# A change to a kernel

A Trainium2 kernel in raw Bass. Each change is traced through the code before it is run; then its result is given, and at the end why.

## The inputs

From the reference program:

~~~python
kernel_name = 'mk_gnn_preln_d2_gnn_r32_39b532'
~~~

The reference program's inputs, by name, type and shape:

~~~text
x: float32 [50000, 256]
src: int32 [25000]
dst: int32 [25000]
edge_attr_10: float32 [25000, 10]
edge_attr_4: float32 [25000, 4]
L0_gnn_w_00_0: float32 [64, 64]
L0_gnn_w_11_0: float32 [64, 64]
L0_gnn_w_01_1: float32 [64, 64]
L0_gnn_w_10_1: float32 [64, 64]
L0_gnn_fc_w1: float32 [10, 64]
L0_gnn_fc_w2: float32 [64, 1]
L1_gnn_W: float32 [8, 256, 32]
L1_gnn_a: float32 [8, 64]
~~~

## The kernel

This version passes the check below. Parts that the changes do not touch are left out, as marked.

~~~python
from contextlib import ExitStack
import numpy as np
import concourse.bass as bass
from concourse import mybir
P = 128
NODES, EDGES, FEAT = 50000, 25000, 256
MUL = 64
HEADS, HID = 8, 32
HIDDEN = 64
TILES = -(-EDGES // P)
EPAD = TILES * P
G = 4
NG = TILES // G
HALF = TILES // 2
GE = G * P
UW = 4 * P
HW = HID + 1
FW = HEADS * HW
# ... lines 19 to 21 left out
TINY = 1.0e-30
SLOPE = 0.2
LEN_IN = 10
# ... lines 25 to 28 left out
D = 5
DK = 4
R3 = 3
# ... lines 32 to 38 stand in the diff
BATCH = 3
BATCHES = -(-NG // BATCH)
KEEP = G * FEAT + GE
LAG = 3 * G
CHUNKS = (NG + 1) // 2
LEN_COLS = -(-CHUNKS // 4) * GE
COPY_ROWS = 500
COPY_RUN = 5
COPY_SLOTS = 2
COPIES = NODES // COPY_ROWS
COPY_ROUNDS = COPIES // COPY_SLOTS
assert TILES % G == 0 and COPY_ROWS % COPY_RUN == 0 and COPIES * COPY_ROWS == NODES and 2 * Q * Q == EPAD
W_SCALE = float(1.0 / np.sqrt(2.0 * MUL) * 1.679177 / np.sqrt(64.0) / np.sqrt(16.0))
W_SCALE_11 = float(W_SCALE / np.sqrt(3.0))
RADIAL_SCALE = float(1.0 / np.sqrt(10.0))
# ... lines 54 to 58 left out
def wait_past(eng, sem, value):
    if value > 0:
        eng.wait_ge(sem, value)
# ... lines 62 to 64 left out
def there(g):
    return 0 <= g < NG
def edges_of(g):
    return slice(g * GE, (g + 1) * GE)
def turns_of(slot, depth):
    return len(range(slot, NG, depth))
def by_edge(table, g):
# ... lines 72 to 77 stand in the diff
    act.add_instruction(mybir.InstLoadActFuncSet(name=nc.get_next_instruction_name(), act_func_set_id=EXP_LN_SET, ins=[], outs=[]))
class Shared:
    pass
def load_lens(eng, sh, lens, done):
    by_group = lens.rearrange("r (g e) -> r g e", e=GE)
    for h in range(2):
        for b in range(4):
            groups = by_group[:, h * CHUNKS + b:min((h + 1) * CHUNKS, NG):4]
            into = sh.lens[32 * b + h * LEN_IN:32 * b + (h + 1) * LEN_IN].rearrange("r (k e) -> r k e", e=GE)
            eng.dma_start(into[:, 0:groups.shape[1]], groups).then_inc(done, 16)
def load_rows(eng, sh, padded, done):
    for k in range(3):
        eng.dma_start(sh.seen[:, k], padded[k:k + EPAD].rearrange("(h q p) -> q h p", h=2, p=P)).then_inc(done, 16)
# ... lines 91 to 103 left out
def order_edges(nc, io, sh):
    PARTS = 4
    PART = EPAD // PARTS
    with ExitStack() as ctx:
# ... lines 108 to 139 left out
        ctx.enter_context(nc.allow_non_contiguous_dma(reason="single columns of the records, where edges are unsorted"))
# ... lines 141 to 237 left out
        def _(dve):
            steps = [0]
            def chain(ins):
                steps[0] += 1
                ins.then_inc(dve_step, 1)
                dve.wait_ge(dve_step, steps[0])
# ... lines 244 to 289 left out
        self.shift = sb("shift", [P, depth, G])
# ... lines 291 to 294 left out
        self.rstd = sb("rstd", [P, kept, G])
# ... lines 296 to 303 left out
def statistics(dve, ln, g, rows, mean_read):
    q = g % ln.depth
    for u in range(G):
        last = dve.bn_stats(ln.parts[:, q, u], rows[:, u])
# ... lines 308 to 311 left out
    for u in range(G):
        last = dve.bn_aggr(ln.mean_var[:, q, u], ln.parts[:, q, u])
# ... lines 314 to 319 left out
def guess_inverse_std(act, ln, g, eps):
    q = g % ln.depth
    act.wait_ge(ln.mean_done, g + 1)
    wait_past(act, ln.guess_ready, g)
    act.activation(ln.log_var[:], ln.mean_var[:, q, :, 1], ACT.Ln, bias=eps[:]).then_inc(ln.log_done, 1)
    act.wait_ge(ln.log_done, g + 1)
    wait_past(act, ln.rstd_ready, g - ln.depth + 1)
    act.activation(ln.guess[:, q], ln.log_var[:], ACT.Exp, scale=-0.5).then_inc(ln.guess_ready, 1)
def inverse_std(dve, ln, g):
# ... lines 329 to 331 left out
    dve.scalar_tensor_tensor(ln.factor[:], ln.mean_var[:, q, :, 1], EPS, ln.guess[:, q], ALU.add, ALU.mult).then_inc(ln.newton_step, 1)
# ... lines 333 to 335 left out
    dve.scalar_tensor_tensor(ln.rstd[:, g % ln.kept], ln.factor[:], 1.5, ln.guess[:, q], ALU.add, ALU.mult).then_inc(ln.rstd_ready, 1)
def shift_by_mean(dve, ln, g):
    q = g % ln.depth
    dve.wait_ge(ln.rstd_ready, g + 1)
    dve.scalar_tensor_tensor(ln.shift[:, q], ln.mean_var[:, q, :, 0], -1.0, ln.rstd[:, g % ln.kept], ALU.mult, ALU.mult).then_inc(ln.shift_ready, 1)
def layers(nc, io, sh):
    with ExitStack() as ctx, ExitStack() as early:
        def tensor(stack, name, shape, dt=F32):
            return stack.enter_context(nc.sbuf_tensor(name, shape, dt))
        sem = lambda name: ctx.enter_context(nc.semaphore(name))
        sems = lambda name, n: [sem(f"{name}{s}") for s in range(n)]
        ps = sh.psum
        rows = tensor(ctx, "rows", [P, D, G, FEAT])
        keep = tensor(ctx, "keep", [P, D, KEEP])
# ... lines 350 to 357 stand in the diff
        scaled = tensor(ctx, "scaled", [P, G, 4])
        starts = tensor(ctx, "starts", [Q, 2])
        delta = tensor(ctx, "delta", [Q, 2, Q + 1])
        rank = tensor(ctx, "rank", [P, Q])
        matched = tensor(ctx, "matched", [P, G, Q])
# ... lines 363 to 365 left out
        rstd_less = tensor(ctx, "rstd_less", [P, TILES])
        scale = tensor(ctx, "scale", [P, TILES])
        src_next = tensor(ctx, "src_next", [P, TILES])
# ... lines 369 to 380 stand in the diff
                                          for k in range(4)]
        src_f = tensor(early, "src_f", [HALF, 2, P])
        group_f = tensor(early, "group_f", [1, NG])
        masks = tensor(early, "masks", [HALF, 2, 2, P])
        ends = tensor(early, "ends", [HALF, 2, P])
        continued = tensor(early, "continued", [HALF, 2, 1])
        carried = tensor(early, "carried", [HALF, 2, P])
        same_cols = tensor(early, "same_cols", [P, TILES])
        wprod = tensor(early, "wprod", [P, HEADS, HID])
        early.close()
        run_max = tensor(ctx, "run_max", [P, R3, GE])
# ... lines 392 to 403 left out
        node_rows = tensor(ctx, "node_rows", [P, 1, FEAT])
        node_turned = tensor(ctx, "node_turned", [P, 2, P])
# ... lines 406 to 408 left out
        hidden_done = sem("hidden_done")
# ... lines 410 to 420 left out
        zh_kept = sems("zh_kept", 2)
# ... lines 422 to 425 left out
        sum_done = sem("sum_done")
        sum_out = sem("sum_out")
        msg_done = sem("msg_done")
        msg_out = sem("msg_out")
        z_done = sem("z_done")
        zturn_done = sem("zturn_done")
# ... lines 432 to 434 left out
        ranks_ready = sem("ranks_ready")
# ... lines 436 to 439 left out
        found_step = sem("found_step")
        from_ready = sem("from_ready")
        scale_ready = sem("scale_ready")
        node_in = sem("node_in")
        node_looked_up = sem("node_looked_up")
        node_found = sem("node_found")
        node_turn_done = sem("node_turn_done")
        node_turn_out = sem("node_turn_out")
# ... lines 448 to 473 left out
        def _(sp):
            def copy(k):
                slot = k % COPY_SLOTS
                wait_past(sp, sh.copied[slot], 16 * (k // COPY_SLOTS))
                some = slice(k * COPY_ROWS, (k + 1) * COPY_ROWS)
                sp.dma_start(io.nodes[some].rearrange("(a b) c -> a (b c)", b=COPY_RUN),
                             io.x[some].rearrange("(a b) c -> a (b c)", b=COPY_RUN)).then_inc(sh.copied[slot], 16)
            def load_masks(j):
                q = j % R3
                wait_past(sp, run_max_done, j - R3 + 1)
                sp.dma_start(scan_mask[:, q], io.masks[:, edges_of(j)].partition_broadcast(SK)).then_inc(masks_in[q], 16)
            def load_kept(j):
                slot = j % D
                if j < D:
                    sp.wait_ge(stored[slot], 16 * turns_of(slot, D))
                    sp.wait_ge(normz.relu_done, NG * G)
# ... lines 490 to 494 left out
            def keep_rows(g):
                sp.wait_ge(norm0.relu_done, (g + 1) * G)
                sp.dma_start(by_edge(io.h_rows, g), rows[:, g % D]).then_inc(rows_kept[g % D], 16)
            def keep_target(g):
                sp.wait_ge(z_done, g + 1)
                sp.wait_ge(prod_ready, g + 1)
# ... lines 501 to 513 stand in the diff
                    sp.wait_ge(msg_done, NG * G)
                else:
                    sp.wait_ge(total_done, (b - 1) * BATCH * G)
                sp.dma_start(sh.from_prev[P - 1:P, b % 2, 0:groups * GE],
                             io.carried[b * BATCH * GE:(b * BATCH + groups) * GE].unsqueeze(0)).then_inc(carried_in[b % 2], 16)
            sp.wait_ge(rows_made, 1)
            sp.dma_start(io.carried.rearrange("(h q p) -> q h p", h=2, p=P), carried[:]).then_inc(rows_stored, 16)
# ... lines 521 to 531 stand in the diff
                if there(g - 5):
# ... lines 533 to 553 stand in the diff
                    load_masks(j + 2)
        @block.gpsimd
        def _(pool):
# ... lines 557 to 561 left out
            def scatter(g, u):
                t = g * G + u
                pool.indirect_dma_start(io.nodes, bass.IndirectOffsetOnAxis(ap=sh.end_rows[:, t:t + 1], axis=0),
                                        target[g % D][:, u], None, bounds_check=bound, oob_is_err=False).then_inc(out_scattered[g % D], 16)
# ... lines 566 to 571 left out
            for g in range(NG):
# ... lines 573 to 575 left out
                if g >= D:
                    wait_past(pool, stored[g % D], 16 * (g // D))
                    wait_past(pool, normz.relu_done, (g - D + 1) * G)
                for u in range(G):
                    gather(target, io.x, sh.own_rows, g, u, own_in)
                    if there(g + 4):
# ... lines 582 to 585 left out
            for slot in range(2):
                pool.wait_ge(zh_kept[slot], 16 * turns_of(slot, 2))
            for g in range(4):
                pool.wait_ge(from_ready, g + 1)
                for u in range(G):
                    gather(by_slot, io.h_rows, from_rows, g, u, rows_in)
                if g == 0:
# ... lines 593 to 606 stand in the diff
                            pool.wait_ge(result_ready, 2 * (j - 4) + u // 2 + 1)
                        scatter(j - 4, u)
# ... lines 609 to 611 left out
        def _(dve):
            done = [0]
            def chain(ins):
                done[0] += 1
                ins.then_inc(dve_step, 1)
                dve.wait_ge(dve_step, done[0])
# ... lines 618 to 651 left out
            def ranks():
# ... lines 653 to 655 left out
                last, value = prod[0:Q, 1, 0:2, 0:2 * Q], prod[0:Q, 1, 2:4, 0:2 * Q]
# ... lines 657 to 675 left out
            def products(g):
# ... lines 677 to 705 left out
            def targets(g):
                slot = g % D
                dve.wait_ge(msg_out, (g + 1) * G)
                dve.wait_ge(own_in[slot], 16 * G * (g // D + 1))
                dve.tensor_tensor(target[slot], target[slot], msg[:, g % 2], ALU.add).then_inc(z_done, 1)
                dve.wait_ge(z_done, g + 1)
                statistics(dve, normz, g, target[slot], normz.shift_ready)
            def target_bias(g):
                wait_past(dve, normz.relu_done, (g - R3 + 1) * G)
                inverse_std(dve, normz, g)
                shift_by_mean(dve, normz, g)
            def scores_out(g):
                dve.wait_ge(scored, (g + 1) * G)
                dve.tensor_tensor(sh.scores[:, NB + g * G:NB + (g + 1) * G],
                                  ps[:, 6 + g % 2, 0:G * HEADS].rearrange("p (u h) -> p u h", u=G),
                                  sh.not_end[:, g * G:(g + 1) * G].unsqueeze(2).broadcast_to([P, G, HEADS]), ALU.add).then_inc(score_out, 1)
            def source_stats(g):
                slot = g % D
                dve.wait_ge(rows_in[slot], 16 * G * (g // D + 1))
                statistics(dve, norm0, g, rows[:, slot], norm0.rstd_ready)
                minus_mean(dve, norm0, g)
            def mark_steps(n, cols):
                q = n % 3
                dve.wait_ge(src_row_in[q], 16 * (n // 3 + 1))
                wait_past(dve, looked_up, n - 1)
                for h in range(2):
                    last = dve.tensor_scalar(steps[:, n % 2, h, 0:cols], src_row[:, q, 0:cols], starts[:, h:h + 1], None, ALU.is_ge)
                last.then_inc(steps_ready, 1)
            def find_rows(j, bank):
                some = slice(j * G, (j + 1) * G)
# ... lines 736 to 741 stand in the diff
                                                    accum_out=place_in[:, u:u + 1])
                last.then_inc(matches_done, 1)
                dve.wait_ge(matches_done, j + 1)
                wait_past(dve, from_ready, j)
                dve.tensor_tensor(found_at[:], by_tile[:, :, Q], place_in[:], ALU.add).then_inc(found_step, 1)
                dve.scalar_tensor_tensor(missed[:], place_in[:], 0.0, rstd_less[:, some], ALU.is_equal, ALU.mult).then_inc(found_step, 1)
                dve.wait_ge(found_step, j * 2 + 1)
                dve.tensor_tensor(from_rows[:, some], found_at[:], sh.edge[:, some], ALU.max).then_inc(from_ready, 1)
                dve.wait_ge(found_step, j * 2 + 2)
# ... lines 751 to 758 stand in the diff
            def maxima(j):
                q = j % R3
                dve.wait_ge(scores_in, j + 1)
                dve.wait_ge(masks_in[q], 16 * (j // R3 + 1))
                if j == 0:
                    before = -BIG
                else:
                    dve.wait_ge(run_max_done, j)
                    before = run_max[0:HEADS, (j - 1) % R3, GE - 1:GE]
                dve.tensor_tensor_scan(ps[0:HEADS, 6], scan_mask[0:HEADS, q, 0], ps[0:HEADS, 6], before,
                                       ALU.add, ALU.max).then_inc(max_done, 1)
# ... lines 770 to 773 left out
                dve.tensor_tensor_scan(run_max[0:SK, q, ::-1], scan_mask[:, q, 1, ::-1], ps[0:SK, 6, ::-1],
                                       sh.after[:, j:j + 1], ALU.add, ALU.max).then_inc(run_max_done, 1)
# ... lines 776 to 795 left out
            def rescale(j):
                dve.wait_ge(total_out, j * G)
                dve.tensor_tensor(carry[:], weighted[:, j % 2, G, :, HID:HW].broadcast_to([P, HEADS, HW]),
                                  total[:, (j - 1) % R3, G - 1], ALU.mult).then_inc(carry_ready, 1)
            def quotients(j):
# ... lines 801 to 803 left out
                dve.reciprocal(inv[:], total[:, j % R3, :, :, HID]).then_inc(result_step, 1)
                dve.wait_ge(result_step, j * 3 + 1)
                for h in range(2):
                    two = slice(2 * h, 2 * h + 2)
                    dve.tensor_tensor(shared_out[:, two].rearrange("p g (h d) -> p g h d", h=HEADS), total[:, j % R3, two, :, 0:HID],
                                      inv[:, two].unsqueeze(3).broadcast_to([P, 2, HEADS, HID]), ALU.mult).then_inc(result_step, 1)
                dve.wait_ge(kept_in[slot], 16 * (j // D + 1))
                for h in range(2):
                    two = slice(2 * h, 2 * h + 2)
                    dve.wait_ge(result_step, j * 3 + 2 + h)
                    dve.tensor_tensor(target[slot][:, two], target[slot][:, two], shared_out[:, two], ALU.add).then_inc(result_ready, 1)
            columns()
            row_marks()
            source_stats(0)
            source_stats(1)
# ... lines 819 to 825 stand in the diff
                    target_bias(g - 3)
                if there(g + 2):
                    source_stats(g + 2)
                if there(g - 2):
# ... lines 830 to 850 stand in the diff
            dve.tensor_copy(sh.after[S2:SK, 0:NG - 1], ps[S2:SK, 7, 1:NG]).then_inc(next_ready, 1)
            for j in range(NG + 3):
                if there(j - 1):
                    logits(j - 1)
                if there(j):
# ... lines 856 to 866 stand in the diff
        @block.tensor
        def _(pe):
            def hidden_chunk(c):
                b, k = c % 4, c // 4
                both = c + CHUNKS < NG
                some = slice(32 * b, 32 * b + (2 if both else 1) * LEN_IN)
                n = (2 if both else 1) * HIDDEN
                wait_past(pe, hidden_done, c - 3)
                pe.matmul(ps[0:n, c % 4], sh.fc1[some, 0:n], sh.lens[some, k * GE:(k + 1) * GE],
                          start=True, stop=True).then_inc(hidden_in, 1)
            def factors(c):
                both = c + CHUNKS < NG
                n = (2 if both else 1) * HIDDEN
                h = 2 if both else 1
                pe.wait_ge(hidden_done, c + 1)
                wait_past(pe, factor_out, c)
                if c >= 2:
# ... lines 884 to 890 stand in the diff
                if u == 0:
                    pe.wait_ge(prod_ready, g + 1)
                wait_past(pe, sum_out, k - 1)
                for c in range(UW // P):
                    last = pe.matmul(ps[:, u % 2, tile_cols(c)], prod[:, g % 2, u, tile_cols(c)],
                                     sel[g % D][:, u], start=(c == 0), stop=True, skip_group_check=True)
                last.then_inc(sum_done, 1)
            def messages(g, u):
                k = g * G + u
                out = ps[:, 4 + u % 2, 0:FEAT]
                vec = out[:, MUL:FEAT].rearrange("p (o m) -> p m o", m=3)
                pe.wait_ge(sum_out, k + 1)
                wait_past(pe, msg_out, k - 1)
                if k == 1:
                    pe.wait_ge(factor_out, 2)
                if u == 3:
                    pe.wait_ge(factor_out, min(g + 3, CHUNKS))
                pe.matmul(out[:, 0:MUL], summed[:, u % 2, tile_cols(0)], sh.w_a[:], start=True, stop=False, skip_group_check=True)
                for m in range(3):
                    last = pe.matmul(vec[:, m], summed[:, u % 2, tile_cols(1 + m)], sh.w_b[:], start=False, stop=(k == 0), skip_group_check=True)
                if k:
                    b = g // BATCH
                    if u == 0 and g % BATCH == 0 or k == 1:
                        pe.wait_ge(carried_in[b % 2], 16 * (b // 2 + 1))
                    pe.wait_ge(msg_out, k)
                    before = msg[:, g % 2, u - 1] if u else msg[:, (g + 1) % 2, G - 1]
                    at = g % BATCH * GE + u * P
                    last = pe.matmul(out, sh.from_prev[:, b % 2, at:at + P], before, start=False, stop=True, skip_group_check=True)
                last.then_inc(msg_done, 1)
            def turn_target(k):
# ... lines 921 to 927 stand in the diff
                pe.wait_ge(zturn_out, k + 1)
                if u == 0:
                    wait_past(pe, score_out, g - 1)
                for c in range(2):
                    last = pe.matmul(ps[:, 6 + g % 2, u * HEADS:(u + 1) * HEADS], zturned[:, k % R3, c], sh.w_dst[:, c, S2:SK],
                                     start=(c == 0), stop=(c == 1))
                last.then_inc(scored, 1)
# ... lines 935 to 942 stand in the diff
                        last = pe.matmul(ps[0:w, bank, u * (Q + 1):(u + 1) * (Q + 1)], steps[:, n % 2, h, u * P:u * P + w],
                                         delta[:, h], start=(h == 0), stop=(h == 1))
                if (tiles[-1] + 1) * P >= cols:
                    last.then_inc(looked_up, 1)
# ... lines 947 to 949 left out
            for c in range(CHUNKS):
                hidden_chunk(c)
                if c == 9:
                    pe.wait_ge(sh.made, 7)
                    pe.wait_ge(ends_made, 1)
                    for h in range(2):
                        last = pe.transpose(ps[:, 6, h * HALF:(h + 1) * HALF], ends[:, h], sh.ident[0:HALF, 0:HALF])
                    last.then_inc(ends_turned, 1)
                if c in (12, 13):
                    factors(c - 12)
# ... lines 960 to 993 stand in the diff
                pe.wait_ge(score_out, NG)
                for c in range(2):
                    last = pe.matmul(ps[0:SK, 7, 0:NG], sh.w_dst[:, c], node_turned[:, c, 0:NG], start=(c == 0), stop=(c == 1))
                last.then_inc(node_scored, 1)
            def turn(j, u):
# ... lines 999 to 1001 left out
                for c in range(2):
                    last = pe.transpose(ps[:, u % 2, tile_cols(c)], rows[:, j % D, u, tile_cols(c)], sh.ident[:])
                last.then_inc(turn_done, 1)
            def project(j, u):
# ... lines 1006 to 1008 left out
                for c in range(2):
                    last = pe.matmul(ps[:, 2 + u % 2, 0:FW], turned[:, u % 2, c], sh.w_c[:, c].rearrange("p h d -> p (h d)"),
                                     start=(c == 0), stop=(c == 1))
                last.then_inc(wh_done, 1)
            def place_scores(j):
                pe.wait_ge(run_max_done, j)
                for u in range(G):
                    t = j * G + u
                    last = pe.transpose(ps[0:SK, 6, tile_cols(u)], sh.scores[:, t:t + NB + 1].rearrange("p t h -> p (t h)"), sh.ident[:])
            def turn_score(j, u):
                pe.wait_ge(wh_out, j * G + u + 1)
                last = pe.transpose(ps[0:HEADS, 6, tile_cols(u)], wh[:, j % R3, u, :, HID], sh.ident[:])
                if u == G - 1:
                    last.then_inc(scores_in, 1)
            def turn_maxima(j):
# ... lines 1024 to 1030 left out
                for k, block in enumerate(blocks):
                    last = pe.transpose(ps[:, 7, k * SK:(k + 1) * SK], block, sh.ident[0:SK, 0:SK])
# ... lines 1033 to 1044 left out
            def add_carried(j, u):
# ... lines 1046 to 1057 left out
                at = j % BATCH * GE + u * P
                pe.matmul(ps[:, 4 + u % 2, 0:FW], sh.from_prev[:, b % 2, at:at + P], before,
                          start=False, stop=True).then_inc(total_done, 1)
            def group(j):
# ... lines 1062 to 1067 left out
                for u in range(G):
# ... lines 1069 to 1073 left out
                    if u == 2 and looks:
                        wait_past(pe, tops_out, j)
                        pe.wait_ge(next_ready, 1)
                        look_up(nth_lookup(j + AHEAD), GE, 7, range(0, 2))
                    if u == 3 and looks:
                        look_up(nth_lookup(j + AHEAD), GE, 7, range(2, G))
                    if sums:
                        add_carried(j - 2, u)
                if turns:
# ... lines 1083 to 1085 left out
                    place_scores(j + 1)
                    turn_score(j + 1, 0)
# ... lines 1088 to 1098 stand in the diff
                    turn(0, u + 1)
                project(0, u)
                if u == 0:
                    turn_nodes()
                if u == 1:
                    score_nodes()
# ... lines 1105 to 1110 stand in the diff
        def _(act):
# ... lines 1112 to 1118 stand in the diff
                act.activation(sh.factors[:, 0:h, c].rearrange("p h u -> p u h"),
                               ps[:, 5, FEAT:FEAT + 2 * G].rearrange("p (u h) -> p u h", h=2)[:, :, 0:h], ACT.Copy).then_inc(factor_out, 1)
            def sums_out(g, u):
                k = g * G + u
                act.wait_ge(sum_done, k + 1)
                wait_past(act, msg_done, k - 1)
                act.activation(summed[:, u % 2], ps[:, u % 2], ACT.Copy).then_inc(sum_out, 1)
            def message_out(g, u):
                if u == 0:
                    wait_past(act, z_done, g - 1)
                act.wait_ge(msg_done, g * G + u + 1)
                act.activation(msg[:, g % 2, u], ps[:, 4 + u % 2, 0:FEAT], ACT.Copy).then_inc(msg_out, 1)
            def target_relu(k):
# ... lines 1132 to 1140 stand in the diff
                act.wait_ge(zturn_done, k + 1)
                act.activation(zturned[:, k % R3], ps[:, 2 + k % 2, 0:FEAT].rearrange("p (c e) -> p c e", c=2),
                               ACT.Copy).then_inc(zturn_out, 1)
            def source_relu(g, u):
                if u == 0:
                    act.wait_ge(norm0.shift_ready, g + 1)
                act.activation(rows[:, g % D, u], rows[:, g % D, u], ACT.Relu,
                               bias=norm0.shift[:, g % D, u:u + 1]).then_inc(norm0.relu_done, 1)
            def load_carried(b):
                groups = min(BATCH, NG - b * BATCH)
                wait_past(act, msg_done, (b - 1) * BATCH * G)
                act.dma_start(sh.from_prev[P - 1:P, b % 2, 0:groups * GE],
                              io.carried[b * BATCH * GE:(b * BATCH + groups) * GE].unsqueeze(0)).then_inc(carried_in[b % 2], 16)
# ... lines 1154 to 1161 left out
            guess_inverse_std(act, norm0, 0, sh.eps)
            for c in range(14, CHUNKS):
# ... lines 1164 to 1167 left out
            guess_inverse_std(act, norm0, 1, sh.eps)
            act.wait_ge(rows_stored, 64)
# ... lines 1170 to 1198 stand in the diff
                wait_past(act, wh_done, k - 1)
                act.activation(turned[:, u % 2].rearrange("p c e -> p (c e)"), ps[:, u % 2, 0:2 * P], ACT.Copy).then_inc(turn_out, 1)
            def projected(j, u):
                if u == 0:
                    act.wait_ge(scale_ready, j + 1)
                    wait_past(act, weighted_ready, 2 * (j - R3 + 1))
                    wait_past(act, scores_in, j - R3 + 1)
                act.wait_ge(wh_done, j * G + u + 1)
                act.activation(wh[:, j % R3, u].rearrange("p h d -> p (h d)"), ps[:, 2 + u % 2, 0:FW], ACT.Copy,
                               scale=scale[:, j * G + u:j * G + u + 1]).then_inc(wh_out, 1)
            def totals_out(j, u):
                if u == 0:
                    wait_past(act, result_ready, 2 * (j - R3 + 1))
                act.wait_ge(total_done, j * G + u + 1)
                act.activation(total[:, j % R3, u].rearrange("p h d -> p (h d)"), ps[:, 4 + u % 2, 0:FW], ACT.Copy,
                               bias=TINY).then_inc(total_out, 1)
# ... lines 1215 to 1241 left out
            for u in range(G):
                if u == 0:
                    rows_out(0, 0)
                if u < G - 1:
                    rows_out(0, u + 1)
# ... lines 1247 to 1253 stand in the diff
          ("src_cols", (P, TILES), I32), ("own_cols", (P, TILES), I32), ("nxt_cols", (P, TILES), I32),
          ("attr", (P, TILES, 4), F32),
          ("lens", (P, LEN_COLS), F32), ("attr_rows", (EPAD, 4), F32), ("lens_rows", (EPAD, LEN_IN), F32), ("w_a", (P, MUL), F32), ("w_b", (P, MUL), F32),
          ("fc_w1", (P, 2 * HIDDEN), F32), ("fc_w2", (P, 2), F32), ("w_c", (P, 2, HEADS, HW), F32),
          ("a", (P, HEADS, 2 * HID), F32))
def build(nc):
    io, sh = Shared(), Shared()
    (io.x, io.src, io.dst, io.src_cols, io.own_cols, io.nxt_cols, io.attr, io.lens, io.attr_rows, io.lens_rows, io.w_a, io.w_b,
     io.fc_w1, io.fc_w2, io.w_c, io.a) = [nc.dram_tensor(name, shape, dt, kind="ExternalInput").ap() for name, shape, dt in INPUTS]
    io.nodes = nc.dram_tensor("nodes", (NODES, FEAT), F32, kind="ExternalOutput").ap()
    work = lambda name, shape, dt=F32: nc.dram_tensor(name, shape, dt, kind="Internal").ap()
    io.h_rows = work("h_rows", (2 * EPAD, FEAT))
    io.keep = work("kept_rows", (NG, P, KEEP))
    io.masks = work("mask_rows", (2, EPAD))
    io.carried = work("carried_rows", (EPAD,))
    io.src_rows = work("src_rows", (EPAD + NG,))
    io.table = work("edge_table", (EPAD, RECORD), I32)
    io.dst_w = work("dst_work", (EPAD + 2,), I32)
    io.lens_w = work("lens_work", (LEN_IN, EPAD))
    with ExitStack() as ctx:
        sb = lambda name, shape, dt=F32: ctx.enter_context(nc.sbuf_tensor(name, shape, dt))
        sem = lambda name: ctx.enter_context(nc.semaphore(name))
        sh.psum = ctx.enter_context(nc.psum_tensor("psum", [P, 8, 512], F32))
        sh.copied = [sem(f"nodes_copied{s}") for s in range(COPY_SLOTS)]
        sh.rows_seen = sem("rows_seen")
        sh.cols_in = sem("cols_in")
        sh.ranked_in = sem("ranked_in")
        sh.nodes_seen = sem("nodes_seen")
        sh.attr_in = sem("attr_in")
        sh.lens_in = sem("lens_in")
        sh.fc_in = sem("fc_in")
        sh.weights_in = sem("weights_in")
        sh.made = sem("made")
        sh.cleared = sem("cleared")
        sh.iota_i = sb("iota_i", [P, P], I32)
        sh.iota = sb("iota", [P, P])
        sh.place_i = sb("place_i", [HALF, 2, P], I32)
        sh.ident = sb("ident", [P, P])
        sh.seen = sb("seen", [HALF, 3, 2, P], I32)
        sh.src_seen = sb("src_seen", [HALF, 2, P], I32)
        sh.group_row = sb("group_row", [1, NG], I32)
        sh.group_node = sb("group_node", [NG, 1], I32)
        sh.edge = sb("edge", [P, TILES], I32)
        sh.rank_i = sb("rank_i", [P, Q], I32)
        sh.src_cols = sb("src_cols_sb", [P, TILES], I32)
        sh.own_cols = sb("own_cols_sb", [P, TILES], I32)
        sh.nxt_cols = sb("nxt_cols_sb", [P, TILES], I32)
        sh.own_rows = sb("own_rows", [P, TILES], I32)
        sh.end_rows = sb("end_rows", [P, TILES], I32)
        sh.end_cols = sb("end_cols", [P, TILES])
        sh.attr = sb("attr_sb", [P, TILES, 4])
        sh.factors = sb("factors", [P, 2, CHUNKS, G])
        sh.lens = sb("lens_sb", [P, LEN_COLS])
        sh.fc1 = sb("fc1", [P, 2 * HIDDEN])
        sh.fc2 = sb("fc2", [P, 2])
        sh.w_a = sb("w_a_sb", [P, MUL])
        sh.w_b = sb("w_b_sb", [P, MUL])
        sh.w_c = sb("w_c_sb", [P, 2, HEADS, HW])
        sh.w_dst = sb("w_dst_sb", [P, 2, SK])
        sh.a_all = sb("a_all", [P, HEADS, 2 * HID])
        sh.from_prev = sb("from_prev", [P, 2, BATCH * GE])
        sh.after = sb("after", [SK, NG])
        sh.eps = sb("eps", [P, 1])
        sh.not_end = sb("not_end", [P, TILES])
        sh.scores = sb("scores", [P, NB + TILES, HEADS])
        sh.ranked = (sh.scores[0:Q, 2 * NB:2 * NB + Q].rearrange("p t h -> p (t h)").bitcast(I32)
                     .rearrange("q (a k h e) -> q a k h e", a=2, k=2, h=2))
        order_edges(nc, io, sh)
        layers(nc, io, sh)
def layout(x, src, dst, edge_attr_10, edge_attr_4, L0_gnn_w_00_0, L0_gnn_w_11_0, L0_gnn_w_01_1, L0_gnn_w_10_1,
# ... lines 1324 to 1329 left out
    lens = np.zeros((P, LEN_COLS), lens_rows.dtype)
    fc_w1 = np.zeros((P, 2 * HIDDEN), L0_gnn_fc_w1.dtype)
    fc_w2 = np.zeros((P, 2), L0_gnn_fc_w2.dtype)
    for c in range(CHUNKS):
        for h in range(2):
            g = h * CHUNKS + c
            if g < NG:
                at = 32 * (c % 4) + h * LEN_IN
# ... lines 1338 to 1370 left out
~~~

## The check

Each version is built for the chip and then run in the instruction-level simulator with its race detector on. The run must end, and the outputs must be finite and agree with the reference within bounds. A version can fail by a data race, a semaphore race, a deadlock, NaN or inf, wrong values, a read of memory that it has not written, or a refusal by the build. The simulator fills memory that was never written with NaN and refuses most reads of bytes that still belong to an earlier tile.

## Change 1, to the kernel above

~~~diff
--- before.py
+++ after.py
@@ -32,7 +32,8 @@
 Q = 112
 RANKED = float(1 << 16)
 AHEAD = 6
-NODE_ROW = AHEAD
+NODE_ROW = 2
+LATE_COPIES = 8
 S2 = 32
 SK = S2 + HEADS
 NB = SK // HEADS - 1
@@ -72,6 +73,8 @@
     return table[edges_of(g)].rearrange("(u p) f -> p u f", p=P)
 def nth_lookup(j):
     return j if j < NODE_ROW else j + 1
+def group_looked_up(n):
+    return n if n < NODE_ROW else n - 1
 def tile_cols(u):
     return slice(u * P, (u + 1) * P)
 def load_exp_and_ln(nc, act):
@@ -350,8 +353,9 @@
         target = [keep[:, s, 0:G * FEAT].rearrange("p (u f) -> p u f", u=G) for s in range(D)]
         sel = [keep[:, s, G * FEAT:KEEP].rearrange("p (u e) -> p u e", u=G) for s in range(D)]
         msg = sh.lens[:, 0:2 * G * FEAT].rearrange("p (q u f) -> p q u f", q=2, u=G)
-        steps = sh.lens[0:Q, 0:4 * GE].rearrange("p (b h e) -> p b h e", b=2, h=2)
         src_row = sh.lens[0:Q, 4 * GE:7 * GE].rearrange("p (b e) -> p b e", b=3)
+        lent = tensor(ctx, "lent", [P, 2, 2, GE])
+        steps = lent[0:Q]
         norm0 = Norm(ctx, nc, "norm0", D, NG)
         normz = Norm(ctx, nc, "normz", R3, R3)
         radial = tensor(ctx, "radial", [P, G])
@@ -369,12 +373,14 @@
         from_rows = tensor(ctx, "from_rows", [P, TILES], I32)
         node_next = tensor(ctx, "node_next", [NG, 1])
         node_at = tensor(ctx, "node_at", [NG, 1], I32)
-        hidden = tensor(early, "hidden", [P, CHUNKS, GE])
+        more_hidden = tensor(early, "hidden", [P, CHUNKS - 4, GE])
+        hidden_of = lambda c: lent[:, c // 2, c % 2] if c < 4 else more_hidden[:, c - 4]
         by_part = tensor(early, "by_part", [P, G, MUL, 3])
         prod = tensor(early, "prod", [P, 2, G, UW])
         summed = tensor(early, "summed", [P, 2, UW])
         zh = tensor(early, "zh", [P, 2, G, FEAT])
         zturned = tensor(early, "zturned", [P, R3, 2, P])
+        zh_of = lambda g: zh[:, g % 2] if g < NG - 2 else prod[:, 1, :, (NG - 1 - g) * FEAT:(NG - g) * FEAT]
         spare = prod[0:HALF, 0].rearrange("p u c -> p (u c)")
         seen_f = spare[:, 0:6 * P].rearrange("p (k h e) -> p k h e", k=3, h=2)
         is_first, is_last, place, work = [spare[:, (6 + 2 * k) * P:(8 + 2 * k) * P].rearrange("p (h e) -> p h e", h=2)
@@ -501,13 +507,16 @@
                 sp.dma_start(io.keep[g], keep[:, g % D]).then_inc(stored[g % D], 16)
             def keep_normed(g):
                 sp.wait_ge(normz.relu_done, (g + 1) * G)
-                sp.dma_start(by_edge(io.h_rows, NG + g), zh[:, g % 2]).then_inc(zh_kept[g % 2], 16)
+                sp.dma_start(by_edge(io.h_rows, NG + g), zh_of(g)).then_inc(zh_kept[g % 2], 16)
             def load_src_row(n, of):
                 q = n % 3
                 wait_past(sp, steps_ready, n - 2)
                 sp.dma_start(src_row[:, q, 0:of.shape[0]], of.partition_broadcast(Q)).then_inc(src_row_in[q], 16)
-            def load_src(j):
-                load_src_row(nth_lookup(j), io.src_rows[edges_of(j)])
+            def load_src(n):
+                if n == NODE_ROW:
+                    load_src_row(n, io.src_rows[EPAD:EPAD + NG])
+                else:
+                    load_src_row(n, io.src_rows[edges_of(group_looked_up(n))])
             def load_carried(b):
                 groups = min(BATCH, NG - b * BATCH)
                 if b < 2:
@@ -521,11 +530,10 @@
             sp.dma_start(io.masks.rearrange("k (h q p) -> q k h p", h=2, p=P), masks[:]).then_inc(rows_stored, 16)
             sp.dma_start(io.src_rows[0:EPAD].rearrange("(h q p) -> q h p", h=2, p=P), src_f[:]).then_inc(rows_stored, 16)
             sp.dma_start(io.src_rows[EPAD:EPAD + NG].unsqueeze(0), group_f[:]).then_inc(rows_stored, 16)
-            for g in range(NG + 5):
-                if there(g):
-                    keep_rows(g)
+            for g in range(NG):
+                keep_rows(g)
                 for k in (2 * g, 2 * g + 1):
-                    if k < COPIES:
+                    if k < COPIES - LATE_COPIES:
                         copy(k)
                 if there(g - 2):
                     keep_target(g - 2)
@@ -533,21 +541,28 @@
                     keep_normed(g - 5)
                 if g == CHUNKS:
                     sp.wait_ge(factor_out, CHUNKS)
-                    for j in range(3):
-                        load_src(j)
-            for j in range(3, AHEAD):
-                load_src(j)
-            load_src_row(NODE_ROW, io.src_rows[EPAD:EPAD + NG])
-            for j in range(AHEAD, AHEAD + 2):
-                load_src(j)
+                    for n in range(3):
+                        load_src(n)
+            keep_normed(NG - 5)
+            keep_target(NG - 2)
+            keep_normed(NG - 4)
+            load_src(3)
+            keep_normed(NG - 3)
+            keep_target(NG - 1)
+            keep_normed(NG - 2)
+            keep_normed(NG - 1)
+            for n in range(4, AHEAD + 3):
+                load_src(n)
             for j in range(3):
                 load_masks(j)
             for b in range(2):
                 load_carried(b)
+            for k in range(COPIES - LATE_COPIES, COPIES):
+                copy(k)
             for j in range(NG):
                 load_kept(j)
                 if there(j + AHEAD + 2):
-                    load_src(j + AHEAD + 2)
+                    load_src(nth_lookup(j + AHEAD + 2))
                 if j % BATCH == 0 and 2 <= j // BATCH + 1 < BATCHES and j >= BATCH:
                     load_carried(j // BATCH + 1)
                 if j >= 1 and there(j + 2):
@@ -593,14 +608,15 @@
                     pool.wait_ge(node_found, 1)
                     pool.indirect_dma_start(node_rows[0:NG, 0], None, io.h_rows,
                                             bass.IndirectOffsetOnAxis(ap=node_at[0:NG, 0:1], axis=0)).then_inc(node_in, 16)
-            for copied in sh.copied:
-                pool.wait_ge(copied, 16 * COPY_ROUNDS)
             for j in range(NG + 4):
                 if there(j + 4):
                     wait_past(pool, turn_done, j * G)
                     pool.wait_ge(from_ready, j + 5)
                     for u in range(G):
                         gather(by_slot, io.h_rows, from_rows, j + 4, u, rows_in)
+                if j == 4:
+                    for copied in sh.copied:
+                        pool.wait_ge(copied, 16 * COPY_ROUNDS)
                 if there(j - 4):
                     for u in range(G):
                         if u % 2 == 0:
@@ -736,6 +752,8 @@
                 by_tile = ps[:, bank, 0:G * (Q + 1)].rearrange("p (u e) -> p u e", u=G)
                 dve.wait_ge(looked_up, nth_lookup(j) + 1)
                 wait_past(dve, scale_ready, j)
+                if nth_lookup(j) == NODE_ROW + 1:
+                    dve.wait_ge(node_found, 1)
                 for u in range(G):
                     t = j * G + u
                     last = dve.scalar_tensor_tensor(matched[:, u], by_tile[:, u, 0:Q], src_next[:, t:t + 1], rank[:], ALU.is_equal, ALU.mult,
@@ -751,8 +769,8 @@
                 dve.tensor_scalar(scale[:, some], missed[:], 1.0, None, ALU.add).then_inc(scale_ready, 1)
             def find_nodes(bank):
                 dve.wait_ge(looked_up, NODE_ROW + 1)
-                dve.wait_ge(from_ready, AHEAD)
-                dve.wait_ge(scale_ready, AHEAD)
+                dve.wait_ge(from_ready, NODE_ROW)
+                dve.wait_ge(scale_ready, NODE_ROW)
                 chain(dve.scalar_tensor_tensor(matched[0:NG, 0], ps[0:NG, bank, 0:Q], node_next[:], rank[0:NG], ALU.is_equal, ALU.mult,
                                                accum_out=place_in[0:NG, 0:1]))
                 dve.tensor_tensor(node_at[:], ps[0:NG, bank, Q:Q + 1], place_in[0:NG, 0:1], ALU.add).then_inc(node_found, 1)
@@ -819,7 +837,7 @@
             weights()
             dve.wait_ge(ends_turned, 1)
             chain(dve.tensor_copy(sh.end_cols[:], ps[:, 6, 0:TILES]))
-            for g in range(NG + 6):
+            for g in range(NG):
                 if there(g - 6):
                     scores_out(g - 6)
                 if there(g - 3):
@@ -830,21 +848,36 @@
                     targets(g - 2)
                 if g == 0:
                     ranks()
-                if there(g):
-                    products(g)
+                products(g)
                 if g == NG - 2:
                     dve.memset(run_max[:], 0.0).then_inc(zeroed, 1)
                     dve.memset(carry[:], 0.0).then_inc(zeroed, 1)
-                if g == NG:
-                    chain(dve.tensor_scalar(rstd_less[:], norm0.rstd[:].rearrange("p g u -> p (g u)"), -1.0, None, ALU.add))
-                if g == NG + 2:
-                    mark_steps(0, GE)
-                    for j in range(1, AHEAD):
-                        mark_steps(j, GE)
-                        find_rows(j - 1, (j - 1) % 2)
-                    mark_steps(NODE_ROW, NG)
-                    find_rows(AHEAD - 1, (AHEAD - 1) % 2)
-                    find_nodes(NODE_ROW % 2)
+            scores_out(NG - 6)
+            target_bias(NG - 3)
+            targets(NG - 2)
+            chain(dve.tensor_scalar(rstd_less[:], norm0.rstd[:].rearrange("p g u -> p (g u)"), -1.0, None, ALU.add))
+            mark_steps(0, GE)
+            mark_steps(1, GE)
+            scores_out(NG - 5)
+            target_bias(NG - 2)
+            targets(NG - 1)
+            scores_out(NG - 4)
+            target_bias(NG - 1)
+            find_rows(0, 4)
+            mark_steps(NODE_ROW, NG)
+            find_rows(1, 5)
+            mark_steps(3, GE)
+            find_nodes(4)
+            mark_steps(4, GE)
+            scores_out(NG - 3)
+            find_rows(2, 5)
+            mark_steps(5, GE)
+            find_rows(3, 4)
+            mark_steps(6, GE)
+            scores_out(NG - 2)
+            find_rows(4, 5)
+            scores_out(NG - 1)
+            find_rows(5, 4)
             dve.wait_ge(zeroed, 2)
             mark_steps(nth_lookup(AHEAD), GE)
             dve.wait_ge(node_scored, 1)
@@ -856,11 +889,13 @@
                     maxima(j)
                 if there(j - 1):
                     weigh(j - 1)
+                if j >= NG - 1 and there(j - 1):
+                    rescale(j - 1)
                 if there(j - 3):
                     quotients(j - 3)
                 if there(j + AHEAD):
                     find_rows(j + AHEAD, 7)
-                if there(j - 1) and j > 1:
+                if 1 < j < NG - 1:
                     rescale(j - 1)
                 if there(j + AHEAD + 1):
                     mark_steps(nth_lookup(j + AHEAD + 1), GE)
@@ -884,7 +919,7 @@
                     pe.wait_ge(msg_out, (c - 2) * G + 2)
                 for u in range(G):
                     at = FEAT + 2 * u
-                    last = pe.matmul(ps[:, 5, at:at + h], hidden[0:n, c, tile_cols(u)], sh.fc2[0:n, 0:h], start=True, stop=True)
+                    last = pe.matmul(ps[:, 5, at:at + h], hidden_of(c)[0:n, tile_cols(u)], sh.fc2[0:n, 0:h], start=True, stop=True)
                 last.then_inc(factor_in, 1)
             def sum_runs(g, u):
                 k = g * G + u
@@ -921,7 +956,7 @@
                 pe.wait_ge(normz.relu_done, k + 1)
                 wait_past(pe, zturn_out, k - 1)
                 for c in range(2):
-                    last = pe.transpose(ps[:, 2 + k % 2, tile_cols(c)], zh[:, k // G % 2, k % G, tile_cols(c)], sh.ident[:])
+                    last = pe.transpose(ps[:, 2 + k % 2, tile_cols(c)], zh_of(k // G)[:, k % G, tile_cols(c)], sh.ident[:])
                 last.then_inc(zturn_done, 1)
             def score_target(k):
                 g, u = k // G, k % G
@@ -935,8 +970,10 @@
             def look_up(n, cols, bank, tiles=range(G)):
                 if tiles[0] == 0:
                     pe.wait_ge(steps_ready, n + 1)
-                    if 2 <= n <= NODE_ROW:
-                        pe.wait_ge(found_step, (n - 2) * 2 + 2)
+                    if n - 2 == NODE_ROW:
+                        pe.wait_ge(node_found, 1)
+                    elif 2 <= n <= AHEAD:
+                        pe.wait_ge(found_step, group_looked_up(n - 2) * 2 + 2)
                 for u in tiles:
                     w = min(P, cols - u * P)
                     for h in range(2):
@@ -960,34 +997,51 @@
             pe.wait_ge(weights_ready, 1)
             pe.wait_ge(hidden_done, CHUNKS)
             sum_runs(0, 0)
-            for g in range(NG + 4):
+            for g in range(NG):
                 for u in range(G):
                     k = g * G + u - LAG
-                    if there(g):
-                        if u < G - 1:
-                            sum_runs(g, u + 1)
-                        elif there(g + 1):
-                            sum_runs(g + 1, 0)
-                        messages(g, u)
+                    if u < G - 1:
+                        sum_runs(g, u + 1)
+                    elif there(g + 1):
+                        sum_runs(g + 1, 0)
+                    messages(g, u)
                     if u == 2 and g + 2 < CHUNKS:
                         factors(g + 2)
-                    if 0 <= k - 1 < TILES:
+                    if k >= 1:
                         turn_target(k - 1)
-                    if 0 <= k - 3 < TILES:
+                    if k >= 3:
                         score_target(k - 3)
-                    if u == 0 and g == NG + 2:
-                        pe.wait_ge(sum_out, NG * G)
-                        pe.wait_ge(ranks_ready, 1)
-                        for n in range(3):
-                            look_up(n, GE, n % 2)
-                    if u == 1 and g == NG + 2:
-                        for n in range(3, AHEAD):
-                            look_up(n, GE, n % 2)
-                        look_up(NODE_ROW, NG, NODE_ROW % 2, range(1))
+            turned_to = TILES - LAG - 1
+            for k in range(turned_to, turned_to + 4):
+                turn_target(k)
+                score_target(k - 2)
+            pe.wait_ge(msg_out, NG * G)
+            pe.wait_ge(ranks_ready, 1)
+            look_up(0, GE, 4)
+            for k in range(turned_to + 4, turned_to + 6):
+                turn_target(k)
+                score_target(k - 2)
+            look_up(1, GE, 5)
+            for k in range(turned_to + 6, TILES - G):
+                turn_target(k)
+                score_target(k - 2)
+            look_up(NODE_ROW, NG, 4, range(1))
+            for k in range(TILES - G, TILES - 2):
+                turn_target(k)
+                score_target(k - 2)
+            look_up(3, GE, 5)
+            for k in range(TILES - 2, TILES):
+                turn_target(k)
+                score_target(k - 2)
+            look_up(4, GE, 4)
+            for k in range(TILES - 2, TILES):
+                score_target(k)
+            look_up(5, GE, 5)
+            look_up(6, GE, 4)
             def turn_nodes():
                 pe.wait_ge(node_in, 16)
                 for c in range(2):
-                    last = pe.transpose(ps[:, 5, c * NG:(c + 1) * NG], node_rows[0:NG, 0, tile_cols(c)], sh.ident[0:NG, 0:NG])
+                    last = pe.transpose(ps[:, 1, FEAT + c * NG:FEAT + (c + 1) * NG], node_rows[0:NG, 0, tile_cols(c)], sh.ident[0:NG, 0:NG])
                 last.then_inc(node_turn_done, 1)
             def score_nodes():
                 pe.wait_ge(node_turn_out, 1)
@@ -1088,11 +1142,9 @@
                     turn_score(j + 1, 1)
                 if there(j):
                     turn_maxima(j)
-            pe.wait_ge(msg_out, NG * G)
+            pe.wait_ge(sum_out, NG * G)
             pe.wait_ge(zturn_out, NG * G)
             pe.wait_ge(zeroed, 2)
-            pe.wait_ge(found_step, 2 * AHEAD)
-            pe.wait_ge(node_found, 1)
             turn(0, 0)
             for u in range(G):
                 if u < G - 1:
@@ -1105,6 +1157,8 @@
             place_scores(0)
             turn_score(0, 0)
             turn_score(0, 1)
+            pe.wait_ge(found_step, 2 * AHEAD)
+            pe.wait_ge(node_found, 1)
             for j in range(NG + 2):
                 group(j)
         @block.scalar
@@ -1112,7 +1166,7 @@
             def silu(c):
                 n = (2 if c + CHUNKS < NG else 1) * HIDDEN
                 act.wait_ge(hidden_in, c + 1)
-                act.activation(hidden[0:n, c], ps[0:n, c % 4], ACT.Silu, scale=RADIAL_SCALE).then_inc(hidden_done, 1)
+                act.activation(hidden_of(c)[0:n], ps[0:n, c % 4], ACT.Silu, scale=RADIAL_SCALE).then_inc(hidden_done, 1)
             def factors_out(c):
                 h = 2 if c + CHUNKS < NG else 1
                 act.wait_ge(factor_in, c + 1)
@@ -1132,9 +1186,13 @@
                 g, u = k // G, k % G
                 if u == 0:
                     act.wait_ge(normz.shift_ready, g + 1)
-                    wait_past(act, zh_kept[g % 2], 16 * (g // 2))
-                wait_past(act, zturn_done, k - 2 * G + 1)
-                act.activation(zh[:, g % 2, u], target[g % D][:, u], ACT.Relu, bias=normz.shift[:, g % R3, u:u + 1],
+                    if g < NG - 2:
+                        wait_past(act, zh_kept[g % 2], 16 * (g // 2))
+                    else:
+                        act.wait_ge(sum_done, (NG - 1) * G)
+                if g < NG - 2:
+                    wait_past(act, zturn_done, k - 2 * G + 1)
+                act.activation(zh_of(g)[:, u], target[g % D][:, u], ACT.Relu, bias=normz.shift[:, g % R3, u:u + 1],
                                scale=normz.rstd[:, g % R3, u:u + 1]).then_inc(normz.relu_done, 1)
             def target_turned(k):
                 wait_past(act, scored, k - R3 + 1)
@@ -1170,29 +1228,43 @@
             for b in range(2):
                 load_carried(b)
             sums_out(0, 0)
-            for g in range(NG + 4):
+            for g in range(NG):
                 for u in range(G):
                     k = g * G + u - LAG
-                    if there(g):
-                        if u < G - 1:
-                            sums_out(g, u + 1)
-                        elif there(g + 1):
-                            sums_out(g + 1, 0)
-                        message_out(g, u)
+                    if u < G - 1:
+                        sums_out(g, u + 1)
+                    elif there(g + 1):
+                        sums_out(g + 1, 0)
+                    message_out(g, u)
                     if u == 2 and g + 2 < CHUNKS:
                         factors_out(g + 2)
-                    if 0 <= k < TILES:
+                    if k >= 0:
                         target_relu(k)
-                    if 0 <= k - 2 < TILES:
+                    if k >= 2:
                         target_turned(k - 2)
                     if there(g + 2):
                         source_relu(g + 2, u)
                     if u == 1 and there(g + 2):
                         guess_inverse_std(act, norm0, g + 2, sh.eps)
-                    if u == 2 and there(g - 1):
+                    if u == (2 if g < NG - 1 else 1) and there(g - 1):
                         guess_inverse_std(act, normz, g - 1, sh.eps)
                     if u == 3 and g % BATCH == 1 and 2 <= g // BATCH + 1 < BATCHES:
                         load_carried(g // BATCH + 1)
+                    if g == NG - 1 and u >= 2:
+                        target_relu(TILES - 3 * G + 2 * (u - 2))
+                        target_relu(TILES - 3 * G + 2 * (u - 2) + 1)
+            to_turn = TILES - LAG - 2
+            for u in range(G):
+                target_relu(TILES - 2 * G + u)
+                if u < G - 1:
+                    target_turned(to_turn + u)
+            guess_inverse_std(act, normz, NG - 1, sh.eps)
+            target_turned(to_turn + 3)
+            target_turned(to_turn + 4)
+            for u in range(G):
+                target_relu(TILES - G + u)
+            for k in range(to_turn + 5, TILES):
+                target_turned(k)
             def rows_out(j, u):
                 k = j * G + u
                 act.wait_ge(turn_done, k + 1)
@@ -1247,7 +1319,7 @@
                 projected(0, u)
                 if u == 1:
                     act.wait_ge(node_turn_done, 1)
-                    act.activation(node_turned[:, :, 0:NG], ps[:, 5, 0:2 * NG].rearrange("p (c e) -> p c e", c=2), ACT.Copy).then_inc(node_turn_out, 1)
+                    act.activation(node_turned[:, :, 0:NG], ps[:, 1, FEAT:FEAT + 2 * NG].rearrange("p (c e) -> p c e", c=2), ACT.Copy).then_inc(node_turn_out, 1)
             for j in range(NG + 2):
                 group(j)
 INPUTS = (("x", (NODES, FEAT), F32), ("src", (EPAD,), I32), ("dst", (EPAD + 2,), I32),
~~~

### Trace

1. Hunks in order:
- NODE_ROW is 2, LATE_COPIES is 8, and `group_looked_up` is new.
- `steps` moves from `sh.lens` to `lent`. `hidden` keeps 21 chunks, with chunks 0..3 in `lent`. `zh_of` puts groups 47 and 48 in `prod[:, 1]`.
- SP: `load_src` takes a lookup number, the tail is unrolled, and 8 copies come late.
- Pool: the `copied` waits move to j == 4.
- DVE: the tail is unrolled, lookups use banks 4/5, `find_nodes` uses bank 4, and `rescale` moves for j >= 48.
- PE: the tail is unrolled. `turn_nodes` moves from bank 5 to bank 1, columns 256..353. Waits before `turn(0, 0)` change.
- ACT: the tail is unrolled, and `node_turned` is read from bank 1.

2. Constants: TILES = 196, NG = 49, CHUNKS = 25, LAG = 12, COPIES = 100. `lent` is 2*2*512*4 = 8192 bytes, and `hidden` loses 4*512*4 = 8192. The early phase is therefore level. Tensors made after `early.close()` start 8 KiB higher in absolute terms, and their total cannot be formed because lines 392 to 403 are left out.

3. Does `steps` overwrite live hidden chunks? `mark_steps(0)` comes after `targets(NG - 2)`, which waits for `msg_out` 192. PE issued `factors(0..3)` long before those messages, and `src_row_in` comes after `factor_out` 25. Closed.

4. Lookup banks. PE: n = 0..6 go to 4,5,4,5,4,5,4. DVE: `find_rows(0,4)`, `(1,5)`, `find_nodes(4)`, `(2,5)`, `(3,4)`, `(4,5)`, `(5,4)`, for n = 0,1,2,3,4,5,6. These agree. Reuse: n=2 waits `found_step` 2, n=3 waits 4, n=4 waits `node_found`, n=5 waits 6, n=6 waits 8. Each follows the DVE read of its bank. The last messages are read out before lookup 0, by `pe.wait_ge(msg_out, NG * G)`.

5. Does `matched` or `place_in` clash between nodes and group 2? `if nth_lookup(j) == NODE_ROW + 1: dve.wait_ge(node_found, 1)` closes it. `find_nodes` itself waits `from_ready` 2 and `scale_ready` 2.

6. PE tail. The main loop ends with turn 182 and score 180. `turned_to` = 183, so turns 183..186 with scores 181..184, then 187..188, 189..191, 192..193, 194..195, then scores 194 and 195. Nothing is missed. ACT: relus in the loop reach 183, the extras are 184..187, then 188..191 and 192..195. Turned copies end at 181 in the loop, then 182..184, 185, 186, and 187..195. Complete.

7. Could the tail deadlock? Relu 184 needs `shift_ready` 47 from `target_bias(46)`, whose guess ACT issues at g=47, u=2. Relu 188 needs `target_bias(47)`, after `scores_out(44)`, which needs `scored` 180, reached in the loop. Guess 48 needs `targets(48)`, which only needs `msg_out` 196. Relu 192 needs `target_bias(48)`, after `scores_out(45)`, `scored` 184; PE score 183 needs `zturn_out` 184, issued before. Score 192 needs `score_out` 47, from `scores_out(46)`, which comes before `find_rows(2, 5)`. No cycle appears.

8. `zh_of(47)` and `zh_of(48)` share `prod[:, 1]`. Its last reader as products is group 47, and ACT waits `sum_done` 192 = 48*4. `products(48)` writes `prod[:, 0]`. Column halves 256:512 and 0:256 are disjoint. Group 46 in `zh[:, 0]` waits `zh_kept[0]` 16*23, covering even groups 0..44; `keep_normed(44)` is the first tail item. Closed.

9. Source rows: n=0..2 at g=25, n=3 after `keep_normed(NG - 4)`, then 4..8, later `nth_lookup(8)` = 9 onward. Load n=8 waits `steps_ready` 6, so row 5 in slot 2 has been consumed. Closed.

10. Copies: k < 92 in the loop and 92..99 later; slots still reach 16*50. Pool waits for both at j == 4 before the first scatter. `rescale` runs once for each j in 2..49. Both close.

11. Bank 1 in the new head. PE: `turn(0, 0)`; then for u=0 `turn(0, 1)` writes `ps[:, 1, 0:256]`, `project(0, 0)`, and `turn_nodes()` writes `ps[:, 1, FEAT + ...]`, same bank, all four quadrants. ACT: `rows_out(0, 0)`, then `rows_out(0, 1)` reads `ps[:, u % 2, 0:2 * P]`, which is bank 1. What orders that read before `turn_nodes`?

12. `turn_nodes` prints one wait, `node_in` 16. That comes from Pool after `node_found`, independent of `rows_out(0, 1)`. The head of `project` is left out; its operand `turned[:, 0]` calls for `turn_out` 1, while the bank 1 read produces `turn_out` 2. `rows_out(0, 1)` itself waits only for `turn_done` 2. On the printed lines nothing orders the ACT read with the PE write.

13. Do disjoint columns save it? The Trainium skill's PSUM page states that a TensorE write and a ScalarE read in one bank and quadrant collide even at disjoint columns. The kernel guards such cases elsewhere: `factors` waits `msg_out`, and `messages` waits `factor_out` at u == 3, for bank 5 with disjoint columns. Formerly `turn_nodes` used bank 5, where no ACT read of turned rows goes.

14. The later side of bank 1: ACT reads the node columns at u == 1. PE's next write there is `turn(0, 3)`, after `score_nodes`, which waits `node_turn_out` 1. Closed.

15. Waits before `turn(0, 0)`: banks 0/1 are covered by `sum_out` 196 and banks 2/3 by `zturn_out` 196. Banks 4/5 are covered before `group(0)` by `found_step` 12 and `node_found`. `node_rows` may overlay an early tensor while turns 192..195 still read `prod[:, 1]`; its address depends on left-out lines, so no finding rests on it.

16. Ranking: the counts and the tail order hold. The one printed place without an order is PE's `turn_nodes` in bank 1 against ACT's `rows_out(0, 1)` in bank 1, a bank conflict independent of values. It depends on the detector treating the whole bank as the unit and on the left-out head of `project` asking no more than its operands need. The forecast is a report of a data race there.

Verdict before the run: it fails with a data race (chance of passing: 42 in 100).

### Result

The version failed with a data race.

~~~text
RaceCondition: Single-core race (core 0)
WRITE(zh) without proper synchronization with prior op READ(zh) that updates zh_kept1 to 368, but this WRITE only waited on zh_kept1 >= 352. The prior op is SDMA packets on HWDGE queue of SP (qSPDynamicHW) engines 0,1,2,3,4,5,6,7,8,9,10,11,12,13,14,15 (#257 on engine 0).
Prior Instruction I-868 :  SP DMACopy wait:S[normz_relu_done]>=184 out=[dt.float32@h_rows_set+12320768:[[256, 128], [32768, 4], [1, 256]]] in=[dt.float32@zh_set+1024:[[2048, 128], [256, 4], [1, 256]]] queue=qSPDynamicHW mode=Copy oob_is_err=True cce_op=AluOpType.bypass single_packet=False ant_dge_precooked=True  update:S[zh_kept1]+=16
Current Instruction I-20823 : ACT Activation wait:S[zturn_done]>=176 out=[dt.float32@zh_set+1792:[[2048, 128], [1, 256]]] in=[dt.float32@keep_set+768:[[7680, 128], [1, 256]], dt.float32@normz_shift_set+3:[[12, 128], [1, 1]], dt.float32@normz_rstd_set+3:[[12, 128], [1, 1]], 0] func=ActivationFunctionType.Relu  update:S[normz_relu_done]++1
~~~

## Trying a fix

The write is ACT's relu of k = 183: `zh` offset 1792 is slot 1, u = 3, and its `zturn_done` wait of 176 is 183 - 8 + 1. The prior read is `keep_normed(45)`, which waits `normz_relu_done` 184 and raises `zh_kept1` to 368. It should follow relu 183. At g = 48, however, u = 2 emits relu 182 and then, through the added `if g == NG - 1 and u >= 2:` lines, 184 and 185; relu 183 comes only at u = 3. Increment 184 is therefore relu 184's, so SP reads group 45 before its last part exists; `turn_target` miscounts likewise. Relus must be emitted in order of k; a wait on 368 would instead let the copy store a stale part. Separately, step 11's bank 1 conflict is real on the printed lines: `turn_nodes` needs `turn_out` 2.

~~~diff
--- before.py
+++ after.py
@@ -1041,4 +1041,5 @@
             def turn_nodes():
                 pe.wait_ge(node_in, 16)
+                pe.wait_ge(turn_out, 2)
                 for c in range(2):
                     last = pe.transpose(ps[:, 1, FEAT + c * NG:FEAT + (c + 1) * NG], node_rows[0:NG, 0, tile_cols(c)], sh.ident[0:NG, 0:NG])
@@ -1251,7 +1252,7 @@
                     if u == 3 and g % BATCH == 1 and 2 <= g // BATCH + 1 < BATCHES:
                         load_carried(g // BATCH + 1)
-                    if g == NG - 1 and u >= 2:
-                        target_relu(TILES - 3 * G + 2 * (u - 2))
-                        target_relu(TILES - 3 * G + 2 * (u - 2) + 1)
+                    if g == NG - 1 and u == G - 1:
+                        for early_k in range(TILES - 3 * G, TILES - 2 * G):
+                            target_relu(early_k)
             to_turn = TILES - LAG - 2
             for u in range(G):
~~~

ACT now emits relus 182, 183, then 184 to 187, so every count names its own tile. Message 195 needs none of the moved relus, and relu 187 needs only `zturn_done` 180, so no cycle arises. `rows_out(0, 1)` needs only work issued before `turn_nodes`, so the new wait can be met. The main risk is a second fault in storage: `node_rows` or another late tensor may overlay `prod[:, 1]`, still read by the last turns, and its address rests on left-out lines. Chance of passing: 77 in 100.

The patched version passed the check.

The run confirms that emission in order of `k` removes the reported fault; the patched version was not run on a chip. It cures: count and tile agree again. Relus 184 and 185 lose their place before `message_out(48, 3)`. No run tested the `turn_out` wait alone, so the need for it is unproven; it holds `turn_nodes` back until `rows_out(0, 1)`. The try calls that conflict real on the printed lines, but the head of `project` is left out, and a wait there may already order the two. The overlay risk in the forecast was a guess at left-out lines.

## Why change 1 failed

A counting semaphore names no tile: the n-th increment stands for tile n - 1 only while the producer issues in tile order. Before the change ACT issued one relu per (g, u) wherever `0 <= k < TILES`, with `k` rising by one, so that held.

By the code a chip would be harmed (not run): in the place of tile 183, `h_rows` may receive what `zh` still holds there from tile 175.

The trace in hindsight. The outcome was reached by a wrong cause. Steps 11 to 13 and 16 decided for bank 1, with the head of `project` left out; the message names `zh`.

Step 6 lists the tiles correctly ("relus in the loop reach 183, the extras are 184..187") but never checks their order. Step 16 is false where it says that "the counts and the tail order hold" and that bank 1 is "the one printed place without an order": the relu order in the printed tail is another. Step 8 checked groups 46, 47 and 48, not 45. Step 7 is wrong that `targets(48)` "only needs `msg_out` 196": it also waits for `own_in`; that did not decide the result.

The bank 1 doubt stays open: no message names that pair, and the patched version adds a wait there together with the relu repair, so its pass does not tell whether the wait was needed. The pass supports the lookup counts and deadlock freedom of steps 4 and 7 in the simulator.

To carry over. When a loop tail is unrolled or extra calls are put into its last trip, write out the issue order of every producer on a counting semaphore and check that the increments which each wait counts still include every tile it stands for. Where the waits go tile by tile, as in `turn_target`, that means issue in tile order.
